# A change to a kernel

A Trainium2 kernel in raw Bass. Each change is traced through the code before it is run; then its result is given, and at the end why.

## The inputs

From the reference program:

~~~python
kernel_name = 'mk_gps_d2_gnn_r64_843e61'
~~~

The reference program's inputs, by name, type and shape:

~~~text
x: float32 [128, 768]
src: int32 [2048]
dst: int32 [2048]
L0_gnn_W1: float32 [768, 6144]
L0_gnn_a_src1: float32 [8, 768]
L0_gnn_a_dst1: float32 [8, 768]
L0_gnn_b1: float32 [6144]
L0_gnn_W2: float32 [6144, 768]
L0_gnn_a_src2: float32 [1, 768]
L0_gnn_a_dst2: float32 [1, 768]
L0_gnn_b2: float32 [768]
L0_mix_Wqkv: float32 [2304, 768]
L0_mix_Wp: float32 [768, 768]
L0_mix_bp: float32 [768]
L0_mix_w_q: float32 [12, 64]
L0_mix_w_k: float32 [12, 64]
L0_ffn_w_router: float32 [8, 768]
L0_ffn_expert_bias: float32 [8]
L0_ffn_Wg: float32 [8, 1536, 768]
L0_ffn_Wu: float32 [8, 1536, 768]
L0_ffn_Wd: float32 [8, 768, 1536]
L0_ffn_sg: float32 [1536, 768]
L0_ffn_su: float32 [1536, 768]
L0_ffn_sd: float32 [768, 1536]
L1_gnn_W1: float32 [768, 256]
L1_gnn_a_src1: float32 [4, 64]
L1_gnn_a_dst1: float32 [4, 64]
L1_gnn_b1: float32 [256]
L1_gnn_W2: float32 [256, 256]
L1_gnn_a_src2: float32 [1, 256]
L1_gnn_a_dst2: float32 [1, 256]
L1_gnn_b2: float32 [256]
L1_gnn_Wm1: float32 [256, 256]
L1_gnn_bm1: float32 [256]
L1_gnn_Wm2: float32 [256, 768]
L1_gnn_bm2: float32 [768]
L1_mix_w_qkv: float32 [768, 2304]
L1_mix_w_proj: float32 [768, 768]
L1_mix_b_proj: float32 [768]
L1_ffn_P: float32 [8, 768, 16]
L1_ffn_C: float32 [8, 64, 16]
L1_ffn_W1: float32 [8, 64, 16, 32]
L1_ffn_b1: float32 [8, 64, 32]
L1_ffn_W2: float32 [8, 64, 32, 16]
L1_ffn_b2: float32 [8, 64, 16]
L1_ffn_G1: float32 [128, 256]
L1_ffn_g1b: float32 [256]
L1_ffn_G2: float32 [256, 768]
L1_ffn_g2b: float32 [768]
~~~

## The kernel

This version passes the check below. Parts that the changes do not touch are left out, as marked.

~~~python
from contextlib import ExitStack
import concourse.bass as bass
from concourse import mybir
P = 128
N = 128
D = 768
KD = D // P
HALF = D // 2
SLOT = 3072
R = 6
S = 3
H0 = 8
# ... lines 13 to 26 left out
AX = mybir.AxisListType.X
# ... lines 28 to 38 left out
UNITS = 32
# ... lines 40 to 63 left out
def build(nc, x_d, src_d, dst_d, stream_d, small_d, wqb_d, wk_d, rows_d, ga_d, brow_d, wsm_d, w13_d, out_d):
    with ExitStack() as ctx:
        def sb(name, shape, dt=F32):
            return ctx.enter_context(nc.sbuf_tensor(name, shape, dt))
        def sem(name):
            return ctx.enter_context(nc.semaphore(name))
        ps = ctx.enter_context(nc.psum_tensor("ps", [P, 8, 512], F32))
# ... lines 71 to 79 left out
        ident = sb("ident", [P, P])
# ... lines 81 to 93 left out
        gz = sb("gz", [P, 1536])
# ... lines 95 to 106 left out
        mhalf = stat[:, 39:51]
        comb = stat[:, 51:78]
        veps = stat[:, 78:79]
        mixa = stat[:, 80:92]
        mst = stat[:, 92:96]
        edg = stat[:, 96:128]
        awt = sb("awt", [12, P])
        wkb = gz[:, 384:384 + D]
        zt1, ATs, dg = gz[:, 0:P], gz[:, P:2 * P], gz[:, 2 * P:3 * P]
        hsf = hsb[:].rearrange("p a n -> p (a n)")
        by_t = lambda t: t.bitcast(BF16).rearrange("p (t n) -> p t n", t=8)
        soh = [by_t(hsf[:, 0:512]), by_t(hsf[:, 512:1024])]
        doh = [by_t(hsf[:, 1024:1536]), by_t(yb[:, 0:512])]
        asb = [hsf[:, 0:FB], hsf[:, FB:2 * FB]]
        hhb = [gz[:, 0:FB], gz[:, FB:2 * FB]]
        L1Z, L1D, L1AT = gz[:, 0:512], gz[:, 512:1024], gz[:, 1024:1536]
        gT, gT2 = yb[:, 0:256], yb[:, 256:512]
        fT = yb[:, 512:768]
        xTf = hTs
        a_rows = ((hTs[:], gqm[:]), (pa[:, 0:D], wkb))
        oT5 = qkv[:, D:D + P]
        xT5 = gz[:, 1152:1152 + P]
        yT, k2 = hsb[:, 0, :], hsb[:, 1, :]
        wsm = qkv[:, 0:1024]
        zz, zTs = hsb[:, 1, 0:512], gqm[:, 256:384]
        scs, se, ww = ps[:, 4, :], gz[:, 512:1024], gz[:, 1024:1536]
        def part_of(c, a, n):
            return raw[:, c % R, a:a + n]
        PW, B2, CST = part_of(L1 + 6, FP, D), part_of(L1 + 6, FB2, P), part_of(L1 + 6, FCST, 1)
        CB, G1 = part_of(L1 + 7, FCC, 512), part_of(L1 + 7, FG1, 512)
        W2 = [part_of(L1 + 8, FW2[0], 1024), part_of(L1 + 11, FW2[1], 1024)]
        G2 = part_of(L1 + 11, FG2, 2 * D)
        w1 = [part_of(L1 + 6, 0, 2048), part_of(L1 + 7, 0, 2048), part_of(L1 + 8, 0, 2048), qkv[:, 0:2048]]
        hg = raw[:, (L1 + 9) % R:(L1 + 9) % R + 2, :].rearrange("p s c -> p (s c)")
        wcat, taken = part_of(L1 + 7, 0, 1024), part_of(L1 + 7, 1024, 512)
        whf = whi[:].rearrange("p s c -> p (s c)")
        w_ab = [whf[:, 2048 * p:2048 * (p + 1)] for p in range(4)]
        z_ab = whf[:, 8192:9216]
        wlf = wlo[:].rearrange("p s c -> p (s c)")
        expand, wTs = wlf[:, 0:2048], wlf[:, 2048:3072]
        tail_h, tail_l = (t[:].rearrange("p b n -> p (b n)")[:, 0:FB] for t in (xTh, xTl))
# ... lines 148 to 153 stand in the diff
        used = sem("used")
        x_in = [sem("x_in_first"), sem("x_in_second")]
        first_in = {c: sem(f"first_in{c}") for c in HALVED}
        pieces_in = [sem("pieces_in0"), sem("pieces_in1")]
        xf_pro_ready = [sem("xf_pro_first"), sem("xf_pro_second")]
        xT5_ready = sem("xT5_ready")
        first_hi = sem("first_hi")
        first_lo = sem("first_lo")
        xf0_ready = sem("xf0_ready")
        cnt_ready = sem("cnt_ready")
        g_out = sem("g_out")
        al_ready = sem("al_ready")
        ffn_out = sem("ffn_out")
        tail_copied = sem("tail_copied")
        tail_ready = sem("tail_ready")
        edges_in = sem("edges_in")
        small_in = sem("small_in")
        wq_in = sem("wq_in")
        wk_in = sem("wk_in")
        brow_in = sem("brow_in")
        row_in = [sem("row_in_even"), sem("row_in_odd")]
        row_free = sem("row_free")
        ga_in = sem("ga_in")
        out_in = sem("out_in")
        pool_chain = sem("pool_chain")
        consts = sem("consts")
        dve_chain = sem("dve_chain")
        onehots = sem("onehots")
        count_out = sem("count_out")
        ln_var = sem("ln_var")
        ln_rstd = sem("ln_rstd")
        xn_ready = sem("xn_ready")
        xT_out = sem("xT_out")
        xTh_ready = sem("xTh_ready")
        xTl_ready = sem("xTl_ready")
        qkv_copied = sem("qkv_copied")
        mix_pe = sem("mix_pe")
        mix_dve = sem("mix_dve")
        mix_act = sem("mix_act")
        h_copied = sem("h_copied")
        hb_out = sem("hb_out")
# ... lines 195 to 223 left out
        silu_done = sem("silu_done")
        hh_ready = sem("hh_ready")
        T_out = sem("T_out")
        hTh_ready = sem("hTh_ready")
        hTl_ready = sem("hTl_ready")
        bias_out = sem("bias_out")
        bias_added = sem("bias_added")
        xf_ready = [sem("xf_first"), sem("xf_second")]
        gh_out = sem("gh_out")
        gh_copied = sem("gh_copied")
        wsm_in = sem("wsm_in")
        w13_in = sem("w13_in")
        block_out = sem("block_out")
        spread4_out = sem("spread4_out")
        AT4_out = sem("AT4_out")
        AT4_copied = sem("AT4_copied")
        agg4_out = sem("agg4_out")
        relu_ready = sem("relu_ready")
        g4_out = sem("g4_out")
        mlp_out = sem("mlp_out")
        squares = sem("squares")
        q_copied = sem("q_copied")
        q_squared = sem("q_squared")
        k_squared = sem("k_squared")
        norms_ready = sem("norms_ready")
        wy_ready = sem("wy_ready")
        y4_ready = sem("y4_ready")
        w1_rounded = sem("w1_rounded")
        w_ab_ready = sem("w_ab_ready")
        z_cleared = sem("z_cleared")
        fold_ready = sem("fold_ready")
        expand_ready = sem("expand_ready")
        zT_out = sem("zT_out")
        zT_copied = sem("zT_copied")
        z_out = sem("z_out")
        zh_ready = sem("zh_ready")
        zz_ready = sem("zz_ready")
        zz_out = sem("zz_out")
        z_ab_ready = sem("z_ab_ready")
        scores_out = sem("scores_out")
        top_ready = sem("top_ready")
        se_ready = sem("se_ready")
# ... lines 266 to 271 stand in the diff
        f_out = sem("f_out")
        f_gelu = sem("f_gelu")
        hid_out = sem("hid_out")
        gelu_done = sem("gelu_done")
        Y_out = sem("Y_out")
        spread_out = sem("spread_out")
        weighted = sem("weighted")
        def onehot_of(a):
            return (iota[:].unsqueeze(1).broadcast_to([P, 8, P]), edg[:, a:a + 8].unsqueeze(2).broadcast_to([P, 8, P]))
        def wait(eng, s, v):
            if not (isinstance(v, int) and v <= 0):
                eng.wait_ge(s, v)
        class Chain:
            def __init__(self, eng, s):
                self.eng, self.s, self.base, self.k = eng, s, 0, 0
            def link(self, ins):
                self.k += 1
                ins.then_inc(self.s, 1)
                self.eng.wait_ge(self.s, self.base + self.k)
        block = ctx.enter_context(nc.Block())
        @block.sync
        def _(sp):
            def load(c, k, land_extra=0):
                n = chunk_len(k)
                sp.dma_start(raw[:, k % R, 0:n], stream_d[c, :, 0:n] if isinstance(c, int)
                             else stream_d[bass.ds(c, 1), :, 0:n].rearrange("a p n -> (a p) n")).then_inc(landed[k % R], 16)
            def load_halves(c):
                a = SLOT // 2
                sp.dma_start(raw[:, c % R, 0:a], stream_d[c, :, 0:a]).then_inc(first_in[c], 16)
                sp.dma_start(raw[:, c % R, a:SLOT], stream_d[c, :, a:SLOT]).then_inc(landed[c % R], 16)
            for half in range(2):
                sp.dma_start(xres[:, half * HALF:(half + 1) * HALF], x_d[:, half * HALF:(half + 1) * HALF]).then_inc(x_in[half], 16)
            for i in range(3):
                sp.dma_start(raw[:, 0, i * PIECE:(i + 1) * PIECE], stream_d[0, :, i * PIECE:(i + 1) * PIECE]).then_inc(
                    pieces_in[i] if i < 2 else landed[0], 16)
                if i == 0:
                    sp.dma_start(edg[:, 0:16].bitcast(I32), src_d).then_inc(edges_in, 16)
                    sp.dma_start(edg[:, 16:32].bitcast(I32), dst_d).then_inc(edges_in, 16)
            load_halves(1)
            load_halves(2)
            sp.dma_start(pa[:, 0:D], wqb_d).then_inc(wq_in, 16)
            load_halves(3)
# ... lines 314 to 382 left out
        def _(pool):
            ch = Chain(pool, pool_chain)
            ch.link(nc.gpsimd.memset(ident[:], 0.0))
            nc.gpsimd.affine_select(out=ident[:], in_=ident[:], compare_op=ALU.not_equal, fill=1.0, base=0,
# ... lines 387 to 407 left out
        def _(act):
# ... lines 409 to 416 left out
            def copy(out, in_, s):
                nc.scalar.activation(out, in_, ACT.Copy).then_inc(s, 1)
            def xT_hi(n):
                for half in range(2):
                    act.wait_ge(xT_out, 2 * n - 1 + half)
                    copy(xTh[:, 3 * half:3 * half + 3, :].rearrange("p b n -> p (b n)"), ps[:, 2 + half, 0:HALF], xTh_ready)
            def xT_first(n):
                act.wait_ge(xT_out, 2 * n - 1)
                copy(xTf[:, 0:HALF], ps[:, 2, 0:HALF], xf_ready[0])
            def x_copy(n, b0):
                for half in range(2):
                    act.wait_ge(stats_read, 2 * n - 3 + half)
                    copy(xres[:, half * HALF:(half + 1) * HALF], ps[:, b0 + half, 0:HALF], x_copied)
            def qkv_copy(i, bank):
                act.wait_ge(used, i + 1)
                n = 512 if i < 4 else 256
                copy(qkv[:, 512 * i:512 * i + n], ps[:, bank, 0:n], qkv_copied)
            def mix_softmax(n):
                act.wait_ge(mix_dve, n)
                nc.scalar.activation(awt[:], ps[0:12, 5, 128:256], ACT.Exp, bias=mst[0:12, 1:2], scale=0.125,
                                     accum_out=mst[0:12, 2:3]).then_inc(mix_act, 1)
            def h_copy(h, d, part, s, v):
# ... lines 439 to 441 left out
                copy(hsb[:, d, 512 * part:512 * part + n], ps[:, part, 0:n], h_copied)
            def soft_exp(n):
                act.wait_ge(score_ready, n)
                nc.scalar.activation(zt1, zt1, ACT.Exp, bias=nm[:, 0:1]).then_inc(exp_done, 1)
            def AT_copy(n):
                act.wait_ge(AT_out, n)
                copy(ATs, ps[:, 4, 128:256], AT_copied)
            def hT_copy(h):
                act.wait_ge(hT_out, h + 1)
                wait(act, al_out, h)
                copy(hTs[:, 0:512], ps[:, 7, :], hT_copied)
                copy(hTs[:, 512:768], ps[:, 4, 256:512], hT_copied)
            def elu_exp(n):
                wait(act, oTl_ready, n - 1)
                for bank in range(2):
                    act.wait_ge(agg_out if bank else agg_first, n)
                    for f, to in ((ACT.Exp, eb), (ACT.Relu, yb)):
# ... lines 459 to 473 left out
            def hi_half(c, half):
# ... lines 475 to 480 left out
                copy(whi[:, c % S, a], raw[:, c % R, a], hi_ready if half else first_hi)
# ... lines 482 to 485 left out
            copy(xTf[:, 0:HALF], ps[:, 2, 0:HALF], xf_pro_ready[0])
            for half in range(2):
                act.wait_ge(xf_pro_ready[half], 1)
                copy(xTh[:, 3 * half:3 * half + 3, :].rearrange("p b n -> p (b n)"), ps[:, 2 + half, 0:HALF], xTh_ready)
            act.wait_ge(landed[0], 16)
            copy(whi[:, 0, 2 * PIECE:SLOT], raw[:, 0, 2 * PIECE:SLOT], hi_ready)
            copy(xT5, xTf[:, 5 * P:D], xT5_ready)
# ... lines 493 to 506 left out
            copy(mixa, ps[:, 5, 256:268], mix_act)
# ... lines 508 to 515 left out
            copy(mixa, ps[:, 5, 256:268], mix_act)
# ... lines 517 to 521 left out
            copy(whi[:, 10 % S, halves2[1]], raw[:, 10 % R, halves2[1]], hi_ready)
# ... lines 523 to 545 left out
            copy(xTh[:].rearrange("p b n -> p (b n)")[:, 0:512], ps[:, 7, :], mix_act)
            copy(xTh[:].rearrange("p b n -> p (b n)")[:, 512:768], ps[:, 2, 0:256], mix_act)
# ... lines 548 to 566 left out
            copy(hsb[:, 0, 0:HALF], ps[:, 5, 0:HALF], g_copied)
            his(32)
            act.wait_ge(al_ready, 1)
            copy(hsb[:, 0, HALF:D], ps[:, 6, 0:HALF], g_copied)
# ... lines 571 to 575 left out
            copy(whi[:, 33 % S, halves2[1]], raw[:, 33 % R, halves2[1]], hi_ready)
            xT_hi(2)
            for half in range(2):
                act.wait_ge(xTl_ready, 3 + half)
                copy(xTf[:, half * HALF:(half + 1) * HALF], ps[:, 2 + half, 0:HALF], xf0_ready)
            his(34)
            act.wait_ge(rscore, 1)
            nc.scalar.activation(stat[:, 128:136], stat[:, 128:136], ACT.Exp, bias=nm[:, 0:1],
# ... lines 584 to 588 left out
            def hT_hi(j, free):
                act.wait_ge(T_out, j + 1)
                act.wait_ge(used, free)
                copy(oTh[:, 0:FB], ps[:, 4, :], hTh_ready)
# ... lines 593 to 610 left out
            copy(tail_h, ps[:, 4, :], tail_copied)
# ... lines 612 to 616 left out
            def q_square(bank, n, at, done):
                act.wait_ge(block_out, done)
                copy(yT[:, at:at + n], ps[:, bank, 0:n], q_copied)
# ... lines 620 to 623 left out
            def w1_round(p):
# ... lines 625 to 627 left out
                    act.wait_ge(w13_in, 16)
                copy(w_ab[p], w1[p], w1_rounded)
            x_copy(3, 5)
            xT_first(3)
            act.wait_ge(gh_out, 1)
            copy(gqm[:, 0:256], ps[:, 5, 0:256], gh_copied)
            act.wait_ge(score_ready, 10)
            for h in range(4):
                nc.scalar.activation(L1Z[:, h * P:(h + 1) * P], L1Z[:, h * P:(h + 1) * P], ACT.Exp,
                                     bias=nm[:, h:h + 1]).then_inc(exp_done, 1)
            q_square(0, 512, 0, 4)
            q_square(1, 256, 512, 6)
            act.wait_ge(AT4_out, 1)
            copy(L1AT, ps[:, 6, :], AT4_copied)
            relu2(gT, 0, "gb1", agg4_out, 1)
            w1_round(0)
            act.wait_ge(g4_out, 1)
            copy(gqm[:, 256:512], ps[:, 5, 256:512], gh_copied)
            w1_round(1)
            act.wait_ge(score_ready, 11)
            nc.scalar.activation(L1Z[:, 0:P], L1Z[:, 0:P], ACT.Exp, bias=nm[:, 0:1]).then_inc(exp_done, 1)
            k_square(2, 512, 0, 10)
            act.wait_ge(AT4_out, 2)
            copy(L1AT[:, 0:P], ps[:, 6, 0:P], AT4_copied)
            k_square(3, 256, 512, 12)
            relu2(gT, 0, "gb2", agg4_out, 2)
            w1_round(2)
            relu2(gT2, 256, "bm1", mlp_out, 1)
            act.wait_ge(fold_ready, 1)
            copy(expand.rearrange("p (m h) -> p m h", h=32), fold.unsqueeze(2).broadcast_to([P, 64, 32]), expand_ready)
            w1_round(3)
            x_copy(4, 2)
            xT_first(4)
            act.wait_ge(z_out, 1)
            z3 = ps[:, 0, 0:P].rearrange("p (s r) -> p s r", r=16)
            zz4 = zz.rearrange("p (s q r) -> p s q r", s=8, q=4)
            for q in (0, 2):
                copy(zz4[:, :, q, :].bitcast(F32R), z3, zh_ready)
            act.wait_ge(zz_out, 1)
            act.wait_ge(z_cleared, 1)
            for half in range(2):
# ... lines 669 to 676 stand in the diff
                act.wait_ge(hid_out, u + 1)
# ... lines 678 to 691 stand in the diff
                                     bias=sm("fg1b")[:, b:b + 1]).then_inc(f_gelu, 1)
        @block.vector
        def _(dve):
            ch = Chain(dve, dve_chain)
            link = ch.link
            V = nc.vector
            def lo(c, k, n=None):
                n = n or split_len(k)
                dve.wait_ge(hi_ready, c + 1)
                V.tensor_tensor(wlo[:, k % S, 0:n], raw[:, k % R, 0:n], whi[:, k % S, 0:n].bitcast(F32),
                                ALU.subtract).then_inc(lo_ready, 1)
            def los(c):
                lo(c, c)
            def stats_half(half):
                return V.bn_stats(bst[:, 6 * half:6 * half + 6], xres[:, half * HALF:(half + 1) * HALF])
            def bank_stats(n, b0, s, v):
                for half in range(2):
                    dve.wait_ge(s, v + half)
                    V.bn_stats(bst[:, 6 * half:6 * half + 6], ps[:, b0 + half, 0:HALF]).then_inc(stats_read, 1)
                dve.wait_ge(stats_read, 2 * n - 2)
            def layernorm(n):
                link(V.bn_aggr(mv, bst))
                V.tensor_scalar(veps, mv[:, 1:2], EPS, None, ALU.add).then_inc(ln_var, 1)
                dve.wait_ge(ln_rstd, n)
                for half in range(2):
                    a = slice(half * HALF, (half + 1) * HALF)
                    wait(dve, x_copied, 2 * n - 3 + half if n > 1 else 0)
                    V.tensor_scalar(xn[:, a], xres[:, a], mv[:, 0:1], rstd, ALU.subtract, ALU.mult).then_inc(xn_ready, 1)
            def xT_lo(n):
                for half in range(2):
                    dve.wait_ge(xTh_ready, 2 * n - 1 + half)
                    b3 = slice(3 * half, 3 * half + 3)
                    V.tensor_tensor(xTl[:, b3, :].rearrange("p b n -> p (b n)"), ps[:, 2 + half, 0:HALF],
                                    xTh[:, b3, :].bitcast(F32).rearrange("p b n -> p (b n)"),
                                    ALU.subtract).then_inc(xTl_ready, 1)
            def xT_second(n):
                dve.wait_ge(xT_out, 2 * n)
                V.tensor_copy(xTf[:, HALF:D], ps[:, 3, 0:HALF]).then_inc(xf_ready[1], 1)
            def add_bias(n, b0):
                dve.wait_ge(bias_out, n)
                V.tensor_tensor(xres[:].rearrange("p (a n) -> p a n", a=2), ps[:, b0:b0 + 2, 0:HALF],
                                xres[:].rearrange("p (a n) -> p a n", a=2), ALU.add).then_inc(bias_added, 1)
# ... lines 734 to 738 left out
            def lo_part(c, half):
                dve.wait_ge(hi_ready, c + 1)
                a = slice(half * (SLOT // 2), (half + 1) * (SLOT // 2))
                return V.tensor_tensor(wlo[:, c % S, a], raw[:, c % R, a], whi[:, c % S, a].bitcast(F32), ALU.subtract)
            def lo_half(c, half):
# ... lines 744 to 748 left out
                V.tensor_tensor(wlo[:, c % S, a], raw[:, c % R, a], whi[:, c % S, a].bitcast(F32),
                                ALU.subtract).then_inc(lo_ready if half else first_lo, 1)
# ... lines 751 to 765 left out
            V.tensor_tensor(wlo[:, 0, 2 * PIECE:SLOT], raw[:, 0, 2 * PIECE:SLOT], whi[:, 0, 2 * PIECE:SLOT].bitcast(F32),
                            ALU.subtract).then_inc(lo_ready, 1)
# ... lines 768 to 774 left out
            def head_scores():
                V.tensor_reduce(mixa, xn[:].rearrange("p (h c) -> p h c", c=64), AX, ALU.add).then_inc(mix_dve, 1)
            halves = lambda t: t.rearrange("p (a n) -> p a n", a=2)
            def mix_max(n_pe):
                dve.wait_ge(mix_pe, n_pe)
                link(V.tensor_reduce(mst[0:12, 0:1], ps[0:12, 5, 128:256], AX, ALU.max))
                V.tensor_scalar(mst[0:12, 1:2], mst[0:12, 0:1], -0.125, None, ALU.mult).then_inc(mix_dve, 1)
            def mix_norm(n_act):
                dve.wait_ge(mix_act, n_act)
                link(V.reciprocal(mst[0:12, 3:4], mst[0:12, 2:3]))
                V.tensor_scalar(awt[:], awt[:], mst[0:12, 3:4], None, ALU.mult).then_inc(mix_dve, 1)
            by_head = lambda t: t.rearrange("p (h c) -> p h c", c=64)
            def mix_weigh(n_act, t):
                dve.wait_ge(mix_act, n_act)
                return V.tensor_tensor(by_head(xn[:]), by_head(t), mixa.unsqueeze(2).broadcast_to([P, 12, 64]), ALU.mult)
# ... lines 790 to 794 left out
            V.tensor_tensor(cnt[:], ps[:, 4, 0:P], ident[:], ALU.add).then_inc(cnt_ready, 1)
# ... lines 796 to 815 left out
            def alpha_diag(h):
# ... lines 817 to 819 left out
                V.tensor_scalar(dg, ident[:], al[:, 0:1], None, ALU.mult).then_inc(diag_ready, 1)
            def alpha_rows(h, d, landed_rows, last=False):
# ... lines 822 to 833 left out
                V.tensor_scalar(dg, ident[:], al[:, 0:1], None, ALU.mult).then_inc(diag_ready, 1)
            def scores(n, e_ap, z, ad):
                dve.wait_ge(E_out, n)
                link(V.scalar_tensor_tensor(z, e_ap, ad, cneg[:], ALU.add, ALU.add))
                link(V.scalar_tensor_tensor(z, z, 0.2, z, ALU.mult, ALU.max))
                V.tensor_reduce(nm[:, 0:1], z, AX, ALU.max, negate=True).then_inc(score_ready, 1)
            def weights(n, z):
                dve.wait_ge(exp_done, n)
                link(V.scalar_tensor_tensor(z, z, 1.0, cnt[:], ALU.mult, ALU.mult, accum_out=den[:, 0:1]))
                link(V.reciprocal(rcp[:, 0:1], den[:, 0:1]))
                V.tensor_scalar(z, z, rcp[:, 0:1], None, ALU.mult).then_inc(A_ready, 1)
            def elu(n):
                dve.wait_ge(y_ready, n)
                V.scalar_tensor_tensor(yb[:], eb[:], 1.0, yb[:], ALU.min, ALU.add).then_inc(elu_ready, 1)
            def o_lo(n, split=True):
                w = D if split else 5 * P
                dve.wait_ge(oTh_ready, n)
                V.scalar_tensor_tensor(oTl[:, 0:w], yb[:, 0:w], -1.0, oTh[:, 0:w].bitcast(F32), ALU.add,
                                       ALU.subtract).then_inc(oTl_ready, 1)
# ... lines 853 to 867 left out
            def step(h, c, d, k, rows, last=False, split=False):
# ... lines 869 to 876 left out
                else:
                    alpha_rows(h, d, rows, last=True)
                    elu(h)
                    V.tensor_tensor(xres[:], xres[:], qkv[:, 0:D], ALU.add).then_inc(x_summed, 1)
# ... lines 881 to 894 left out
            V.tensor_tensor(xTl[:].rearrange("p b n -> p (b n)")[:, 0:512], ps[:, 7, :],
                            xTh[:].rearrange("p b n -> p (b n)")[:, 0:512].bitcast(F32), ALU.subtract)
            V.tensor_tensor(xTl[:].rearrange("p b n -> p (b n)")[:, 512:768], ps[:, 2, 0:256],
                            xTh[:].rearrange("p b n -> p (b n)")[:, 512:768].bitcast(F32), ALU.subtract).then_inc(mix_dve, 1)
# ... lines 899 to 917 left out
            link(V.tensor_tensor(al[:, 0:2], al[:, 0:2], al[:, 2:4], ALU.add))
            V.tensor_scalar(dg, ident[:], al[:, 0:1], None, ALU.mult).then_inc(diag_ready, 1)
# ... lines 920 to 932 left out
            link(V.tensor_reduce(mx[:, 0:1], sc, AX, ALU.max))
# ... lines 934 to 936 left out
            def router_top():
                dve.wait_ge(rexp_done, 1)
                link(V.reciprocal(rcp[:, 0:1], den[:, 0:1]))
                link(V.tensor_scalar(sc, sc, rcp[:, 0:1], None, ALU.mult))
                link(V.tensor_tensor(sel, sc, sm("ebias"), ALU.add))
# ... lines 942 to 944 left out
            def router_weights():
                link(V.tensor_scalar(sel, iota[:, 0:8], v8[:, 0:1], None, ALU.is_equal))
                link(V.scalar_tensor_tensor(sel, iota[:, 0:8], v8[:, 1:2], sel, ALU.is_equal, ALU.add))
                link(V.tensor_tensor(sel, sel, sc, ALU.mult))
                link(V.tensor_reduce(den[:, 0:1], sel, AX, ALU.add))
                link(V.tensor_scalar(den[:, 0:1], den[:, 0:1], 1e-9, None, ALU.add))
                link(V.reciprocal(rcp[:, 0:1], den[:, 0:1]))
                link(V.tensor_scalar(comb[:, 3:27].rearrange("p (e t) -> p e t", t=3),
                                     sel.unsqueeze(2).broadcast_to([P, 8, 3]), rcp[:, 0:1], None, ALU.mult))
            def hT_lo(j):
                dve.wait_ge(hTh_ready, j + 1)
                V.tensor_tensor(oTl[:, 0:FB], ps[:, 4, :], oTh[:, 0:FB].bitcast(F32), ALU.subtract).then_inc(hTl_ready, 1)
# ... lines 957 to 981 left out
            V.tensor_tensor(tail_l, ps[:, 4, :], tail_h.bitcast(F32), ALU.subtract).then_inc(tail_ready, 1)
# ... lines 983 to 987 left out
            to4 = lambda t: t.unsqueeze(2).broadcast_to([P, 4, P])
            dve.wait_ge(ga_in, 16)
            dve.wait_ge(gh_copied, 1)
            link(V.tensor_tensor(eb[:, 0:512].rearrange("p (a n) -> p a n", a=2),
                                 gqm[:, 0:256].unsqueeze(1).broadcast_to([P, 2, 256]),
                                 pa[:, 0:512].rearrange("p (a n) -> p a n", a=2), ALU.mult))
            link(V.tensor_reduce(al, eb[:, 0:512].rearrange("p (h c) -> p h c", c=64), AX, ALU.add))
            V.tensor_tensor(b4(L1D), ident[:].unsqueeze(1).broadcast_to([P, 4, P]), to4(al[:, 0:4]),
                            ALU.mult).then_inc(diag_ready, 1)
            V.tensor_tensor(fold, ident[:, 0:64], ident[:, 64:128], ALU.add).then_inc(fold_ready, 1)
            dve.wait_ge(spread4_out, 1)
            hd = lambda t, h: t[:, h * P:(h + 1) * P]
            for h in range(4):
                ins = V.scalar_tensor_tensor(hd(L1Z, h), ps[:, 6, h * P:(h + 1) * P], al[:, 4 + h:5 + h], cneg[:],
                                             ALU.add, ALU.add)
            link(ins)
            link(V.scalar_tensor_tensor(L1Z, L1Z, 0.2, L1Z, ALU.mult, ALU.max))
            V.tensor_reduce(nm, b4(L1Z), AX, ALU.max, negate=True).then_inc(score_ready, 1)
# ... lines 1006 to 1009 left out
            link(V.tensor_tensor(b4(L1Z), b4(L1Z), cnt[:].unsqueeze(1).broadcast_to([P, 4, P]), ALU.mult))
            link(V.tensor_reduce(den, b4(L1Z), AX, ALU.add))
            link(V.tensor_scalar(den, den, 1e-16, None, ALU.add))
            link(V.reciprocal(rcp, den))
            V.tensor_tensor(b4(L1Z), b4(L1Z), to4(rcp), ALU.mult).then_inc(A_ready, 1)
            def w1_split(p):
                dve.wait_ge(w1_rounded, p + 1)
                V.scalar_tensor_tensor(w_ab[p], w_ab[p].bitcast(F32), CST, w1[p], ALU.mult, ALU.add).then_inc(w_ab_ready, 1)
            dve.wait_ge(q_squared, 2)
            V.tensor_reduce(stat[:, 100:106], b6(xn[:]), AX, ALU.add).then_inc(squares, 1)
            V.tensor_reduce(sums[:, 0:6], b6(yT), AX, ALU.add)
# ... lines 1021 to 1024 left out
            V.tensor_scalar(hd(L1D, 0), ident[:], al[:, 0:1], None, ALU.mult).then_inc(diag_ready, 1)
            z = hd(L1Z, 0)
            dve.wait_ge(spread4_out, 2)
            link(V.scalar_tensor_tensor(z, ps[:, 6, 0:P], al[:, 1:2], cneg[:], ALU.add, ALU.add))
            link(V.scalar_tensor_tensor(z, z, 0.2, z, ALU.mult, ALU.max))
            V.tensor_reduce(nm[:, 0:1], z, AX, ALU.max, negate=True).then_inc(score_ready, 1)
            dve.wait_ge(exp_done, 14)
            link(V.scalar_tensor_tensor(z, z, 1.0, cnt[:], ALU.mult, ALU.mult, accum_out=den[:, 0:1]))
            link(V.tensor_scalar(den[:, 0:1], den[:, 0:1], 1e-16, None, ALU.add))
            link(V.reciprocal(rcp[:, 0:1], den[:, 0:1]))
            V.tensor_scalar(z, z, rcp[:, 0:1], None, ALU.mult).then_inc(A_ready, 1)
            dve.wait_ge(k_squared, 1)
            V.tensor_reduce(stat[:, 106:110], b4(k2[:, 0:512]), AX, ALU.add)
            V.tensor_reduce(sums[:, 6:10], b4(ps[:, 2, :]), AX, ALU.add)
            dve.wait_ge(k_squared, 2)
            V.tensor_reduce(stat[:, 110:112], b6(k2[:, 512:D]), AX, ALU.add).then_inc(squares, 1)
            link(V.tensor_reduce(sums[:, 10:12], b6(ps[:, 3, 0:256]), AX, ALU.add))
            w1_split(0)
            fct, both = stat[:, 136:142], stat[:, 142:148]
            link(V.tensor_tensor(fct, sums[:, 0:6], sums[:, 6:12], ALU.mult))
            dve.wait_ge(norms_ready, 2)
            link(V.tensor_tensor(both, rn[:, 0:6], rn[:, 6:12], ALU.mult))
            link(V.tensor_tensor(fct, fct, both, ALU.mult))
            link(V.tensor_scalar(fct, fct, float(N), None, ALU.add))
            link(V.reciprocal(fct, fct))
            link(V.tensor_tensor(both, both, rn[:, 6:12], ALU.mult))
            link(V.tensor_tensor(fct, fct, both, ALU.mult))
            for b in range(KD):
                ins = V.scalar_tensor_tensor(yT[:, b * P:(b + 1) * P], yT[:, b * P:(b + 1) * P],
                                             fct[:, b:b + 1], k2[:, b * P:(b + 1) * P], ALU.mult, ALU.mult)
            link(ins)
            V.memset(zz.rearrange("p (s q r) -> p s q r", s=8, q=4)[:, :, 3, 2:16], 0.0)
            V.memset(zz.rearrange("p (s q r) -> p s q r", s=8, q=4)[:, :, 3, 0:2], 1.0).then_inc(wy_ready, 1)
            dve.wait_ge(block_out, 16)
            V.tensor_tensor(yT[:, 0:512], ps[:, 4, :], yT[:, 0:512], ALU.mult).then_inc(y4_ready, 1)
            w1_split(1)
            w1_split(2)
            w1_split(3)
            dve.wait_ge(block_out, 18)
            V.tensor_tensor(yT[:, 512:D], ps[:, 1, 0:256], yT[:, 512:D], ALU.mult).then_inc(y4_ready, 1)
            bank_stats(4, 2, F_out, 3)
            layernorm(4)
            xT_second(4)
            add_bias(2, 6)
            dve.wait_ge(zT_out, 1)
            V.tensor_copy(zTs, ps[:, 5, 0:P]).then_inc(zT_copied, 1)
            zz4 = zz.rearrange("p (s q r) -> p s q r", s=8, q=4)
            dve.wait_ge(zh_ready, 2)
            V.tensor_tensor(zz4[:, :, 1, :], ps[:, 0, 0:P].rearrange("p (s r) -> p s r", r=16), zz4[:, :, 0, :],
                            ALU.subtract).then_inc(zz_ready, 1)
            dve.wait_ge(scores_out, 1)
            for s in range(8):
                ins = V.max(tv[:, 8 * s:8 * s + 8], scs[:, 64 * s:64 * s + 64])
# ... lines 1078 to 1085 stand in the diff
                for s in range(4 * g, 4 * g + 4):
                    ins = V.match_replace(out=taken[:, 64 * s:64 * s + 64], in_to_replace=tv[:, 8 * s:8 * s + 8],
# ... lines 1088 to 1114 stand in the diff
                V.tensor_tensor(xres[:, a], ps[:, 2 + half, 0:HALF], xres[:, a], ALU.add).then_inc(x_ready, 1)
        @block.tensor
        def _(pe):
            mm = nc.tensor.matmul
            def ready(c):
                pe.wait_ge(lo_ready, c + 1)
            def part3(out, sh, sl, wh, wl, first, last, shared=False):
                mm(out, sh, wh, start=first, stop=False, skip_group_check=shared)
                mm(out, sh, wl, start=False, stop=False, skip_group_check=shared)
                return mm(out, sl, wh, start=False, stop=last, skip_group_check=shared)
            def up(out, k, n, xh, xl, between=None):
                for t in range(KD):
                    if between and t == KD - 1:
                        between()
                    if k in NATIVE and t == KD - 1:
                        return mm(out, xT5, raw[:, k % R, t * n:(t + 1) * n], start=False, stop=True)
                    ins = part3(out, xh[:, t, :], xl[:, t, :], whi[:, k % S, t * n:(t + 1) * n],
                                wlo[:, k % S, t * n:(t + 1) * n], t == 0, t == KD - 1)
                return ins
            def down(banks, k, off, ts, sh, sl, first=False, last=False):
                for i, t in enumerate(ts):
                    for half in range(2):
                        a = off + i * D + half * HALF
                        ins = part3(ps[:, banks[half], 0:HALF], sh[:, t * P:(t + 1) * P], sl[:, t * P:(t + 1) * P],
                                    whi[:, k % S, a:a + HALF], wlo[:, k % S, a:a + HALF],
                                    first and i == 0, last and i == len(ts) - 1)
                return ins
            def transpose6(src, n):
                for half in range(2):
                    pe.wait_ge(xn_ready, 2 * n - 1 + half)
                    for b in range(3 * half, 3 * half + 3):
                        ins = nc.tensor.transpose(ps[:, 2 + half, (b % 3) * P:(b % 3 + 1) * P], src[:, b * P:(b + 1) * P], ident[:])
                    ins.then_inc(xT_out, 1)
            def first_up():
                out = ps[:, 0, :]
                at = lambda t: slice(512 * t, 512 * t + 512)
                for t in range(4):
                    if t % 2 == 0:
                        pe.wait_ge(pieces_in[t // 2], 16)
                    if t % 3 == 0:
                        pe.wait_ge(xf_pro_ready[t // 3], 1)
# ... lines 1156 to 1220 left out
            def to_rows(v):
                pe.wait_ge(mix_dve, v)
                nc.tensor.transpose(ps[0:12, 5, 128:256], mixa, ident[:]).then_inc(mix_pe, 1)
            def to_columns(v):
                pe.wait_ge(mix_dve, v)
                nc.tensor.transpose(ps[:, 5, 256:268], awt[:], ident[0:12, 0:12]).then_inc(mix_pe, 1)
# ... lines 1227 to 1234 left out
            def A_transpose(n):
                pe.wait_ge(A_ready, n)
                nc.tensor.transpose(ps[:, 4, P:2 * P], zt1, ident[:]).then_inc(AT_out, 1)
            def h_transpose(h, d):
                pe.wait_ge(h_copied, 2 * h + 2)
                wait(pe, hT_copied, 2 * h)
                for b in range(4):
                    nc.tensor.transpose(ps[:, 7, b * P:(b + 1) * P], hsb[:, d, b * P:(b + 1) * P], ident[:])
                wait(pe, AT_copied, h)
                for b in range(4, 6):
                    ins = nc.tensor.transpose(ps[:, 4, (b - 2) * P:(b - 1) * P], hsb[:, d, b * P:(b + 1) * P], ident[:])
# ... lines 1246 to 1261 left out
            def add_x(banks, half, first=False):
                mm(ps[:, banks[half], 0:HALF], ident[:], xres[:, half * HALF:(half + 1) * HALF], start=first, stop=False)
# ... lines 1264 to 1320 left out
            for b in range(6):
                out = ps[:, 7, b * P:(b + 1) * P] if b < 4 else ps[:, 2, (b - 4) * P:(b - 3) * P]
                ins = nc.tensor.transpose(out, qkv[:, 2 * D + b * P:2 * D + (b + 1) * P], ident[:])
# ... lines 1324 to 1380 left out
            def T(j, d):
                pe.wait_ge(hh_ready, j + 1)
                wait(pe, hTl_ready, j)
                for b in range(4):
                    ins = nc.tensor.transpose(ps[:, 4, b * P:(b + 1) * P], hhb[d][:, b * P:(b + 1) * P], ident[:])
# ... lines 1386 to 1453 left out
            for h in range(4):
                ins = nc.tensor.transpose(ps[:, 6, h * P:(h + 1) * P], L1Z[:, h * P:(h + 1) * P], ident[:])
# ... lines 1456 to 1475 left out
            nc.tensor.transpose(ps[:, 6, 0:P], L1Z[:, 0:P], ident[:]).then_inc(AT4_out, 1)
# ... lines 1477 to 1519 left out
            keep_busy(3, 4)
            transpose6(xn, 4)
            keep_busy(5, 4)
            for t in range(KD):
                if t % 3 == 0:
                    pe.wait_ge(xf_ready[t // 3], 2)
                ins = mm(ps[:, 5, 0:P], PW[:, t * P:(t + 1) * P], xTf[:, t * P:(t + 1) * P], start=t == 0, stop=t == KD - 1)
            ins.then_inc(zT_out, 1)
            for t in range(KD):
                ins = mm(ps[:, 0, 0:P], xTf[:, t * P:(t + 1) * P], PW[:, t * P:(t + 1) * P], start=t == 0, stop=t == KD - 1)
            ins.then_inc(z_out, 1)
            pe.wait_ge(zT_copied, 1)
            mm(ps[:, 4, :], zTs, CB, start=True, stop=True).then_inc(scores_out, 1)
            pe.wait_ge(zz_ready, 1)
            for p in range(4):
                ins = nc.tensor.transpose(ps[:, 1, p * P:(p + 1) * P], zz[:, p * P:(p + 1) * P], ident[:])
            ins.then_inc(zz_out, 1)
            unit = lambda u: (2 * (u // 4) + u % 2, u % 4 // 2)
            def hidden(u):
                b, g = unit(u)
                for i in range(2):
                    p = 2 * g + i
                    ins = mm(ps[:, u % 4, 256 * i:256 * i + 256], w_ab[p][:, b * P:(b + 1) * P], z_ab[:, 256 * p:256 * p + 256],
                             start=True, stop=True)
                ins.then_inc(hid_out, 1)
            def spread_weights(u):
                b, g = unit(u)
                mm(ps[:, SPREAD[u % 3], :], expand[:, b * P:(b + 1) * P], wTs[:, 512 * g:512 * g + 512],
                   start=True, stop=True).then_inc(spread_out, 1)
            def project(u, last=False):
                b, g = unit(u)
                for s4 in range(4):
                    at = (16 * s4 + b) * 16
                    ins = mm(ps[32 * s4:32 * s4 + 16, 6, g * P:(g + 1) * P], W2[g][:, at:at + 16],
                             hg[:, 512 * (u % HELD) + s4 * P:512 * (u % HELD) + (s4 + 1) * P], start=False, stop=last,
                             skip_group_check=True)
                ins.then_inc(Y_out, 1)
            pe.wait_ge(z_ab_ready, 2)
            pe.wait_ge(w_ab_ready, 4)
            for u in range(4):
                hidden(u)
            pe.wait_ge(bias_added, 2)
            mm(ps[:, 6, 0:256], brow[96:97, 0:P], brow[96:97, 0:256], start=True, stop=False, skip_group_check=True)
            keep_busy(8, 7)
            for g in range(2):
                for u in (4 + 2 * g, 5 + 2 * g):
                    pe.wait_ge(gelu_done, u - 3)
                    hidden(u)
                pe.wait_ge(wcat_ready, 1 + g)
                for s in range(4):
                    at = 512 * g + s * P
                    ins = nc.tensor.transpose(ps[:, (5, 7)[g], s * P:(s + 1) * P], wcat[:, at:at + P], ident[:])
                ins.then_inc(wT_out, 1)
            pe.wait_ge(expand_ready, 1)
            pe.wait_ge(wT_copied[0], 1)
            spread_weights(0)
            spread_weights(1)
            pe.wait_ge(wT_copied[1], 1)
            spread_weights(2)
            there(L1 + 11)
            for s in range(8):
                mm(ps[32 * (s % 4):32 * (s % 4) + 16, 6, (s // 4) * P:(s // 4 + 1) * P], B2[:, 16 * s:16 * s + 16],
                   wTs[:, s * P:(s + 1) * P].bitcast(F32), start=False, stop=False, skip_group_check=True)
            for u in range(0, UNITS, 2):
                pe.wait_ge(weighted, u + 2)
                for v in (u + 3, u + 4):
                    if v < UNITS:
# ... lines 1587 to 1592 stand in the diff
                    hidden(u + AHEAD + 1)
            pe.wait_ge(c_copied, 1)
            for b in range(2):
                for g in range(2):
                    ins = mm(ps[:, 1 - b, 0:P], G1[:, 256 * g + b * P:256 * g + (b + 1) * P],
                             cT[:, g * P:(g + 1) * P], start=g == 0, stop=g == 1)
                ins.then_inc(f_out, 1)
            for t in range(2):
                pe.wait_ge(f_gelu, t + 1)
                for half in range(2):
                    ins = mm(ps[:, 2 + half, 0:HALF], fT[:, t * P:(t + 1) * P],
                             G2[:, D * t + half * HALF:D * t + (half + 1) * HALF], start=t == 0, stop=t == 1)
                    if t == 1:
                        ins.then_inc(F_out, 1)
def kernel(**inputs):
    import concourse.bacc as bacc
    import numpy as np
    from concourse.bass_utils import run_bass_kernel_spmd
    a = {k: np.asarray(v) for k, v in inputs.items()}
    def up(w, c0, n):
        return w[:, c0:c0 + n].reshape(KD, P, n).transpose(1, 0, 2).reshape(P, KD * n)
    def down(w, k0, n):
        return w[k0 * P:(k0 + n) * P].reshape(n, P, D).transpose(1, 0, 2).reshape(P, n * D)
    stream = np.zeros((NCH, P, SLOT), np.float32)
    def put(c, *parts):
        at = 0
        for p in parts:
            stream[c, :, at:at + p.shape[1]] = p
            at += p.shape[1]
        assert at == chunk_len(c)
    def put_qkv(cs, w):
        for i, c in enumerate(cs):
            put(c, up(w, 512 * i, 512 if i < 4 else 256))
    w1, w2 = a["L0_gnn_W1"], a["L0_gnn_W2"]
    put_qkv(range(5), a["L0_mix_Wqkv"].T)
    for h in range(2):
        put(5 + 2 * h, up(w1, D * h, 512))
        put(6 + 2 * h, up(w1, D * h + 512, 256))
    for h in range(2, H0):
        put(3 * h + 3, up(w1, D * h, 512))
        put(3 * h + 4, up(w1, D * h + 512, 256), down(w2, KD * (h - 2), 2))
        put(3 * h + 5, down(w2, KD * (h - 2) + 2, 4))
# ... lines 1635 to 1655 left out
    small = np.concatenate([
# ... lines 1657 to 1659 left out
        np.broadcast_to(a["L0_ffn_expert_bias"], (P, 8)),
        part(a["L1_gnn_b1"], 2), part(a["L1_gnn_b2"], 2), part(a["L1_gnn_bm1"], 2), part(a["L1_ffn_g1b"], 2)], 1)
    rows = lambda v, n=P: np.broadcast_to(v.reshape(1, -1), (n, v.size))
# ... lines 1663 to 1672 left out
    ww = np.zeros((4, 2, 4, 16, 2048), np.float32)
    for s in range(8):
        cc[s, :, s] = a["L1_ffn_C"][s].T
        bb[:, :, s] = a["L1_ffn_b2"][s]
        ww[s // 2, s % 2, 0:3] = a["L1_ffn_W1"][s].transpose(1, 0, 2).reshape(16, 2048)
        ww[s // 2, s % 2, 3, 0:2] = a["L1_ffn_b1"][s].reshape(2048)
    ww = ww.reshape(4, P, 2048)
# ... lines 1680 to 1683 left out
    put(L1 + 6, ww[0], pz, bb.reshape(P, P), cst.reshape(P, 1))
    put(L1 + 7, ww[1], cc.reshape(P, 512), g1.reshape(P, 512))
    put(L1 + 8, ww[2], w2x[0])
# ... lines 1687 to 1689 left out
    arrays = {
        "x_in_d": a["x"], "src_d": a["src"].reshape(P, 16), "dst_d": a["dst"].reshape(P, 16), "stream_d": stream,
        "small_d": small, "wqb_d": rows(a["L0_mix_w_q"]), "wk_d": rows(a["L0_mix_w_k"]), "rows_d": a_rows, "ga_d": ga,
        "brow_d": brow, "wsm_d": wsm, "w13_d": ww[3],
# ... lines 1694 to 1700 left out
~~~

## The check

Each version is built for the chip and then run in the instruction-level simulator with its race detector on. The run must end, and the outputs must be finite and agree with the reference within bounds. A version can fail by a data race, a semaphore race, a deadlock, NaN or inf, wrong values, a read of memory that it has not written, or a refusal by the build. The simulator fills memory that was never written with NaN and refuses most reads of bytes that still belong to an earlier tile. The race detector takes semaphore waits and drains, with what follows from them, as order. Queue order serves between TensorE's matmuls and transposes, except in the row-tile case below; on another engine it does not order a compute instruction's write after an earlier compute instruction's read, whatever the distance. It also counts as data races, when nothing orders them, two engines on one PSUM bank and 32-partition quadrant, reads included; two matmuls from different row tiles of one tiling mode into one bank and quadrant; and two Pool instructions in which different Q7 cores both read or both write the same 16 partitions, the cores being counted from each operand's start partition. A wait on an engine's compute instruction covers its earlier compute instructions. Most reads of SBUF or PSUM bytes last written under another tensor's name are refused, padding included.

## Change 1, to the kernel above

~~~diff
--- before.py
+++ after.py
@@ -148,6 +148,7 @@
         cT, fold = eb[:, 0:256], eb[:, 512:576]
         tv, tden = gqm[:, 0:64], gqm[:, 64:72]
         t4 = gqm[:, 128:160]
+        rden, rdenT = gz[:, 0:256], gz[:, 256:512]
         landed = [sem(f"landed{i}") for i in range(R)]
         hi_ready = sem("hi_ready")
         lo_ready = sem("lo_ready")
@@ -266,6 +267,9 @@
         top_exp = sem("top_exp")
         se_exp = sem("se_exp")
         wcat_ready = sem("wcat_ready")
+        rden_ready = sem("rden_ready")
+        rdenT_out = sem("rdenT_out")
+        rdenT_copied = sem("rdenT_copied")
         wT_out = sem("wT_out")
         wT_copied = [sem("wT_first"), sem("wT_second")]
         c_copied = sem("c_copied")
@@ -669,8 +673,6 @@
                 r = slice(64 * half, 64 * half + 64)
                 copy(z_ab[r, :].rearrange("p (a j n) -> p a j n", a=4, j=2)[:, :, half, :],
                      ps[r, 1, :].rearrange("p (a n) -> p a n", a=4), z_ab_ready)
-            act.wait_ge(top_ready, 1)
-            nc.scalar.activation(t4, t4, ACT.Exp).then_inc(top_exp, 1)
             act.wait_ge(se_ready, 1)
             nc.scalar.activation(se, se, ACT.Exp).then_inc(se_exp, 1)
             def gelu(u, d):
@@ -678,14 +680,15 @@
                 wait(act, Y_out, u - HELD + 1)
                 at = 512 * (u % HELD)
                 nc.scalar.activation(hg[:, at:at + 512], ps[:, d, :], ACT.Gelu_apprx_tanh).then_inc(gelu_done, 1)
-            for d in range(3):
-                gelu(d, d)
+            gelu(0, 0)
             act.wait_ge(wT_out, 1)
             copy(wTs[:, 0:512], ps[:, 5, :], wT_copied[0])
+            gelu(1, 1)
+            gelu(2, 2)
+            act.wait_ge(top_ready, 1)
+            nc.scalar.activation(t4, t4, ACT.Exp).then_inc(top_exp, 1)
             for u in range(3, UNITS):
                 gelu(u, u % 4)
-            act.wait_ge(Y_out, UNITS)
-            copy(cT, ps[:, 6, 0:256], c_copied)
             for b in range(2):
                 act.wait_ge(f_out, b + 1)
                 nc.scalar.activation(fT[:, b * P:(b + 1) * P], ps[:, 1 - b, 0:P], ACT.Gelu_apprx_tanh,
@@ -1078,8 +1081,6 @@
             link(ins)
             v3 = tv.rearrange("p (s k) -> p s k", k=8)
             by_s = lambda t: t.rearrange("p (s m) -> p s m", m=64)
-            V.tensor_tensor(t4.rearrange("p (s k) -> p s k", k=4), v3[:, :, 0:4], v3[:, :, 0:1].broadcast_to([P, 8, 4]),
-                            ALU.subtract).then_inc(top_ready, 1)
             V.tensor_tensor(by_s(se), by_s(scs), v3[:, :, 0:1].broadcast_to([P, 8, 64]), ALU.subtract).then_inc(se_ready, 1)
             link(V.memset(v3[:, :, 4:8], 3e38))
             for g in range(2):
@@ -1088,27 +1089,33 @@
                                           in_values=scs[:, 64 * s:64 * s + 64], imm_value=-3e38)
                 link(ins)
                 if g == 0:
-                    dve.wait_ge(top_exp, 1)
-                    link(V.tensor_reduce(tden, t4.rearrange("p (s k) -> p s k", k=4), AX, ALU.add))
-                    link(V.reciprocal(tden, tden))
                     dve.wait_ge(se_exp, 1)
                 gs = slice(256 * g, 256 * g + 256)
                 link(V.scalar_tensor_tensor(ww[:, gs], taken[:, gs], -3e38, se[:, gs], ALU.is_equal, ALU.mult))
-                link(V.tensor_tensor(by_s(ww[:, gs]), by_s(ww[:, gs]),
-                                     tden[:, 4 * g:4 * g + 4].unsqueeze(2).broadcast_to([P, 4, 64]), ALU.mult))
                 w4 = wcat[:, 512 * g:512 * g + 512].rearrange("p (s a m) -> p s a m", s=4, a=2)
                 w3 = by_s(ww[:, gs])
                 link(V.tensor_copy(w4[:, :, 0, :].bitcast(F32R), w3))
                 V.tensor_tensor(w4[:, :, 1, :], w3, w4[:, :, 0, :], ALU.subtract).then_inc(wcat_ready, 1)
-            dve.wait_ge(wT_out, 2)
-            V.tensor_copy(wTs[:, 512:1024], ps[:, 7, :]).then_inc(wT_copied[1], 1)
             def weigh_hidden(u, d):
                 dve.wait_ge(gelu_done, u + 1)
                 dve.wait_ge(spread_out, u + 1)
                 b = hg[:, 512 * (u % HELD):512 * (u % HELD) + 512]
                 V.tensor_tensor(b, b, ps[:, SPREAD[u % 3], :], ALU.mult).then_inc(weighted, 1)
-            for u in range(UNITS):
+            V.tensor_tensor(t4.rearrange("p (s k) -> p s k", k=4), v3[:, :, 0:4], v3[:, :, 0:1].broadcast_to([P, 8, 4]),
+                            ALU.subtract).then_inc(top_ready, 1)
+            weigh_hidden(0, 0)
+            dve.wait_ge(wT_out, 2)
+            V.tensor_copy(wTs[:, 512:1024], ps[:, 7, :]).then_inc(wT_copied[1], 1)
+            for u in range(1, UNITS):
                 weigh_hidden(u, u % 4)
+                if u == 4:
+                    dve.wait_ge(top_exp, 1)
+                    link(V.tensor_reduce(tden, t4.rearrange("p (s k) -> p s k", k=4), AX, ALU.add))
+                    V.reciprocal(rden.rearrange("p (s r) -> p s r", r=32),
+                                 tden.unsqueeze(2).broadcast_to([P, 8, 32])).then_inc(rden_ready, 1)
+            dve.wait_ge(rdenT_copied, 1)
+            dve.wait_ge(Y_out, UNITS)
+            V.tensor_tensor(cT, ps[:, 6, 0:256], rdenT, ALU.mult).then_inc(c_copied, 1)
             for half in range(2):
                 dve.wait_ge(F_out, 5 + half)
                 a = slice(half * HALF, (half + 1) * HALF)
@@ -1587,6 +1594,12 @@
                         spread_weights(v)
                 for v in (u, u + 1):
                     project(v, last=v >= UNITS - 4)
+                if u == UNITS - 6:
+                    pe.wait_ge(rden_ready, 1)
+                    pe.wait_ge(gelu_done, UNITS - 3)
+                    for g in range(2):
+                        ins = mm(ps[:, 0, g * P:(g + 1) * P], rden[:, g * P:(g + 1) * P], ident[:], start=True, stop=True)
+                    ins.then_inc(rdenT_out, 1)
                 if u + AHEAD < UNITS:
                     pe.wait_ge(gelu_done, u + AHEAD - 2)
                     hidden(u + AHEAD)
~~~

### Trace

1. The diff, in order.
 - Names: `rden, rdenT = gz[:, 0:256], gz[:, 256:512]`, SBUF views over the old `L1Z` columns.
 - Semaphores: `rden_ready`, `rdenT_out`, `rdenT_copied`.
 - ACT, first hunk: the `top_ready` wait and the exp of `t4` leave the place before `se_ready`.
 - ACT, second hunk: `gelu(0, 0)`, then the `wT_out` wait and the `wTs` copy, then `gelu(1, 1)`, `gelu(2, 2)`, then the `t4` exp. The `Y_out` wait and the `cT` copy at the end are removed.
 - DVE: the `t4` subtraction moves after the `wcat` loop; `tden` no longer scales `ww`; `weigh_hidden(0, 0)` moves before the `wT_out` 2 wait; at `u == 4` `tden` is reduced and `rden` is written; at the end `cT` is made from PSUM bank 6 and `rdenT`.
 - PE: at `u == UNITS - 6` (26), two matmuls put `rden` transposed into bank 0, columns 0 to 255, with `rdenT_out`.

2. The `se` part. DVE issues `se_ready` after the `link(ins)` that closes the eight `V.max`, so `v3[:, :, 0:1]` is settled. ACT waits `se_ready` 1, exps `se` and raises `se_exp`, and DVE waits that at g = 0. Removing the `top_exp` wait from g = 0 takes away only the two `tden` instructions and the scaling that used it. `ww` now depends on `taken` (linked) and `se` (waited). This closes.

3. The moved `t4` subtraction reads `v3[:, :, 0:4]`. The `link(V.memset(v3[:, :, 4:8], 3e38))` writes columns 4 to 7 of each group of eight, so columns 0 to 3 still hold the top four. The values are intact.

4. ACT's gelu order against PE. The ACT lines are now `gelu(0, 0)`, `act.wait_ge(wT_out, 1)`, `copy(wTs[:, 0:512], ...)`, `gelu(1, 1)`. Question: does `wT_out` reach 1 with only one gelu done? PE first runs `hidden(u)` for u = 0 to 3, then for g = 0 runs `for u in (4 + 2 * g, 5 + 2 * g)`, that is u = 4 and u = 5, with `pe.wait_ge(gelu_done, u - 3)`.
 - u = 4: waits `gelu_done` 1, met by `gelu(0, 0)`.
 - u = 5: waits `gelu_done` 2, which needs `gelu(1, 1)`.
 - Only after both come `pe.wait_ge(wcat_ready, 1)`, the four transposes into bank 5, and `ins.then_inc(wT_out, 1)`.

5. The other end of that cycle. `gelu_done` is raised once per call, in `...Gelu_apprx_tanh).then_inc(gelu_done, 1)`, and the second call now stands after `act.wait_ge(wT_out, 1)` on ACT's own queue. The skill's PSUM page calls ScalarE's queue strict FIFO, and a wait in the stream holds what follows it. PE stands at `gelu_done >= 2` with the value 1; ACT stands at `wT_out >= 1` with the value 0. `wT_out` has its printed increment only after PE's stalled wait. In the former order `for d in range(3): gelu(d, d)` gave `gelu_done` 3 before the `wT_out` wait, so u = 5 passed. Now neither side moves, on every schedule.

6. Can the omitted lines supply a count? The semaphore `gelu_done` is incremented in the printed `gelu` body; `wT_out` in the printed PE loop. A left-out increment of either would have made the old counts wrong, since PE's `u - 3` and `gelu_done` `u + 1` in `weigh_hidden` take exactly one per unit. The cycle stands on printed lines.

7. DVE during that stall. It finishes both `wcat` halves and the `top_ready` subtraction, then `weigh_hidden(0, 0)` waits `gelu_done` 1 (met) and `spread_out` 1. PE gives `spread_out` only after `wT_copied[0]`, beyond its stall. DVE is thus a third engine waiting, not a rescuer.

8. The remaining new semaphores. `rden_ready`: DVE increments at u = 4, PE waits at u = 26. `rdenT_out`: PE increments; no diff line waits for it. `rdenT_copied`: DVE waits `dve.wait_ge(rdenT_copied, 1)`, but its only other appearance is its creation. No instruction copies bank 0 to `rdenT` and none increments `rdenT_copied`. The omitted lines belong to the kernel before the change, where that name does not exist, so they cannot either. Even were the first cycle absent, DVE would wait for ever here, `c_copied` would stay 0 and PE would stop at `pe.wait_ge(c_copied, 1)`. `gz[:, 256:512]` would also not hold the intended transpose.

9. The new matmuls. `rden[:, g * P:(g + 1) * P]` as stationary and `ident` as moving give out[m, n] = rden[n, 128g + m]. Row m = 32·s4 + r carries group s = 4g + s4, which matches bank 6's layout in `project`. Operands are SBUF and the output is PSUM, so they are legal.

10. Bank 0 at u = 26. The first loop trip continues with `hidden(u + AHEAD)` after units 0 to 7 were issued, so AHEAD is 8 by the order of units, and u = 22 issues 30 and 31. The last unit with u % 4 == 0 is 28, and `gelu_done` 29 (`UNITS - 3`) covers ACT's read of bank 0 for it. No bank conflict shows here.

11. `rden` over old `L1Z` columns: DVE writes at u = 4, after waits such as `scores_out` on PE work that follows the last printed `L1Z` transpose. The DVE reciprocal reads `tden` after a link. `cT` on DVE takes one PSUM input (bank 6) and one SBUF input, which the PSUM page permits.

12. Ranking. Nothing racing appears before the stall: the changed accesses up to it are covered by links or waits. The earliest fault is the PE/ACT cycle of steps 4 and 5, with `gelu_done` stuck at 1 and `wT_out` at 0, certain on any schedule. The missing producer of `rdenT_copied` is a second certain hang. The forecast is a deadlock.

Verdict before the run: it deadlocks (chance of passing: 2 in 100).

### Result

The version deadlocked.

~~~text
DeadlockException: Deadlock detected!
simulate(): machine quiescent with 47 timeline(s) still parked — deadlock:
  core 0 I-1751: parked on SemWait { wait: SyncWait { sync_type: semaphore, id: 244, ant_name: Some("spread_out"), wait_mode: sem_ge_imm, wait_value: Some(1), wait_reg: None }, receive_overhead_ns: 7 }
  core 0 I-317: parked on SemWait { wait: SyncWait { sync_type: semaphore, id: 177, ant_name: Some("x_ready"), wait_mode: sem_ge_imm, wait_value: Some(1), wait_reg: None }, receive_overhead_ns: 0 }
  core 0 I-3324: parked on SemWait { wait: SyncWait { sync_type: semaphore, id: 242, ant_name: Some("gelu_done"), wait_mode: sem_ge_imm, wait_value: Some(2), wait_reg: None }, receive_overhead_ns: 29 }
[cut]
~~~

## Trying a fix

Steps 4 and 5 found it: I-3324 parked on `gelu_done` 2 is PE before `hidden(5)`. Step 7 gives I-1751, DVE on `spread_out` 1. ACT's `wT_out` wait must follow `gelu(1, 1)`. Step 8's missing producer of `rdenT_copied` needs an ACT copy after the last gelu.

~~~diff
--- before.py
+++ after.py
@@ -682,7 +682,7 @@
                 nc.scalar.activation(hg[:, at:at + 512], ps[:, d, :], ACT.Gelu_apprx_tanh).then_inc(gelu_done, 1)
             gelu(0, 0)
+            gelu(1, 1)
             act.wait_ge(wT_out, 1)
             copy(wTs[:, 0:512], ps[:, 5, :], wT_copied[0])
-            gelu(1, 1)
             gelu(2, 2)
             act.wait_ge(top_ready, 1)
@@ -690,4 +690,6 @@
             for u in range(3, UNITS):
                 gelu(u, u % 4)
+            act.wait_ge(rdenT_out, 1)
+            copy(rdenT, ps[:, 0, 0:256], rdenT_copied)
             for b in range(2):
                 act.wait_ge(f_out, b + 1)
~~~

Two gelus let PE pass u = 5 and raise `wT_out`; the third and fourth, behind the copy and `top_ready`, serve u = 6 and 7. The final ACT copy reads bank 0 after both transposes, and `c_copied` keeps the later f matmul off that bank until it is read. The remaining risk is in unprinted values: the seed row of `brow` must likely be zero, since bank 6 is now scaled whole, and `gz` must be free. Chance of passing: 87 in 100.

The patched version passed the check.

The pass confirms the patched program as a whole, in the simulator and not on a chip; neither hunk was run alone. The patch cures both hangs. It gives up part of the reorder: the `wTs` copy again stands behind `gelu(1, 1)`, though still ahead of `gelu(2, 2)`. Moving `hidden(5)` on PE behind the first transposes would also break the first cycle. Two details before the run were too strict. `gelu(2, 2)` stands behind the `wTs` copy only, and `gelu(3, 3)` behind the `top_ready` wait too. The copy to `rdenT` had to follow `gelu(28, 0)`, whose count PE waits for before the two matmuls, but not the last gelu. That the `brow` seed row is zero and that `gz` is free were guesses at left-out lines.

## Why change 1 failed

The deciding rule is the one of step 5: on an engine's in-order stream, nothing after an unmet wait runs. Before the change `for d in range(3)` stood ahead of the `wT_out` wait and protected the PE loop. A chip would hang too, since the semaphores form the cycle; the skill's debugging page lists unsatisfiable semaphore waits as a cause of hangs.

The trace in hindsight. Steps 4 and 5 decided it, and step 7's DVE stop is borne out too; the printed part of the message does not show ACT's entry or the counts reached. Step 8's second fault stands on the printed code, but the first run stalled before reaching it, and a version with only that fault was not run. The patched version supplies both the data and the increment. Step 10's AHEAD of 8 was inferred, its constant being left out; its "No bank conflict shows here" could not be tested by the deadlocked run, but the patched version ran through those lines and passed.

To carry over. When a producer call is moved behind a wait on its own engine, list which counts the other engine needs before it can raise that wait's semaphore; and for each new semaphore, find an increment for every wait.
